# A change to a kernel

A Trainium2 kernel in raw Bass. Each change is traced through the code before it is run; then its result is given, and at the end why.

## The inputs

The reference program's inputs, by name, type and shape:

~~~text
L0_attn_a_x: float32 [8, 256, 128]
L0_attn_a_in_proj_w: float32 [512, 128]
L0_attn_a_in_proj_b: float32 [512]
L0_attn_a_conv_w: float32 [256, 1, 4]
L0_attn_a_conv_b: float32 [256]
L0_attn_a_x_proj_w: float32 [40, 256]
L0_attn_a_dt_proj_w: float32 [256, 8]
L0_attn_a_dt_proj_b: float32 [256]
L0_attn_a_A_log: float32 [256, 16]
L0_attn_a_D_param: float32 [256]
L0_attn_a_out_proj_w: float32 [128, 256]
L0_attn_a_out_proj_b: float32 [128]
L0_attn_b_W: float32 [384, 128]
L0_attn_b_b: float32 [384]
L0_ffn_w_qr: float32 [4, 128]
L0_ffn_w_kvr: float32 [4, 128]
L0_ffn_w_q: float32 [4, 512, 128]
L0_ffn_w_kv: float32 [4, 1024, 128]
L0_ffn_w_out: float32 [4, 128, 512]
L0_ffn_null_kv: float32 [2, 4, 8, 1, 64]
L0_ffn_null_token: float32 [1, 1, 128]
L1_attn_a_W_qk: float32 [128, 128]
L1_attn_a_W_v: float32 [128, 128]
L1_attn_a_alibi_slope: float32 [1]
L1_attn_b_w_attn: float32 [384, 128]
L1_attn_b_w_proj: float32 [128, 128]
L1_ffn_W_r: float32 [128, 128]
L1_ffn_W_k: float32 [128, 128]
L1_ffn_W_v: float32 [128, 128]
L1_ffn_mu_r: float32 [128]
L1_ffn_mu_k: float32 [128]
L2_attn_a_Wq: float32 [128, 128]
L2_attn_a_bq: float32 [128]
L2_attn_a_Wk: float32 [128, 128]
L2_attn_a_bk: float32 [128]
L2_attn_a_Wv: float32 [128, 128]
L2_attn_a_bv: float32 [128]
L2_attn_a_Wo: float32 [128, 128]
L2_attn_a_bo: float32 [128]
L2_attn_a_R: float32 [8, 8]
L2_attn_b_Wq: float32 [128, 128]
L2_attn_b_bq: float32 [128]
L2_attn_b_Wk: float32 [128, 128]
L2_attn_b_bk: float32 [128]
L2_ffn_router_w: float32 [128, 8]
L2_ffn_router_b: float32 [8]
L2_ffn_w1: float32 [8, 128, 512]
L2_ffn_b1: float32 [8, 512]
L2_ffn_w2: float32 [8, 512, 128]
L2_ffn_b2: float32 [8, 128]
L2_ffn_ow1: float32 [128, 512]
L2_ffn_ob1: float32 [512]
L2_ffn_ow2: float32 [512, 128]
L2_ffn_ob2: float32 [128]
L3_attn_a_Wq: float32 [1024, 128]
L3_attn_a_bq: float32 [1024]
L3_attn_a_Wk: float32 [1024, 128]
L3_attn_a_bk: float32 [1024]
L3_attn_a_Wv: float32 [1024, 128]
L3_attn_a_bv: float32 [1024]
L3_attn_a_Wo: float32 [128, 1024]
L3_attn_a_bo: float32 [128]
L3_attn_b_Wq: float32 [128, 128]
L3_attn_b_Wk: float32 [128, 128]
L3_attn_b_Wv: float32 [128, 128]
L3_attn_b_Wo: float32 [128, 128]
L3_ffn_in_proj_w: float32 [4, 384, 128]
L3_ffn_in_proj_b: float32 [4, 384]
L3_ffn_out_proj_w: float32 [4, 128, 128]
L3_ffn_out_proj_b: float32 [4, 128]
L3_ffn_ln1_w: float32 [4, 128]
L3_ffn_ln1_b: float32 [4, 128]
L3_ffn_lin1_w: float32 [4, 512, 128]
L3_ffn_lin1_b: float32 [4, 512]
L3_ffn_lin2_w: float32 [4, 128, 512]
L3_ffn_lin2_b: float32 [4, 128]
L3_ffn_ln2_w: float32 [4, 128]
L3_ffn_ln2_b: float32 [4, 128]
L3_ffn_gate_w: float32 [4, 128]
L3_ffn_gate_b: float32 [4]
~~~

## The kernel

This version passes the check below. Parts that the changes do not touch are left out, as marked.

~~~python
from contextlib import ExitStack
import concourse.bass as bass
import numpy as np
from concourse import mybir
F32 = mybir.dt.float32
BF16 = mybir.dt.bfloat16
ALU = mybir.AluOpType
ACT = mybir.ActivationFunctionType
AX_X = mybir.AxisListType.X
P = 128
B, T, D = 8, 256, 128
TT = T // P
# ... lines 13 to 26 left out
    def sem(self, name):
        s = self.nc.alloc_semaphore(f"{self.name}_{name}")
        self.sems.append(s)
        return s
# ... lines 31 to 37 left out
class Steps:
    def __init__(self, eng, sem):
        self.eng, self.sem, self.n = eng, sem, 0
# ... lines 41 to 43 left out
    def wait(self):
        self.eng.wait_ge(self.sem, self.n)
# ... lines 46 to 48 left out
    def restart(self):
        self.wait()
        self.eng.sem_clear(self.sem)
        self.n = 0
def layer_norm_stage(nc, g, name, big=None, have=0):
    first = TT * have
    groups = [range(t, min(t + 4, NT)) for t in range(first, NT, 4)]
    with Stage(nc, name) as st:
# ... lines 57 to 64 left out
        with nc.Block() as block:
# ... lines 66 to 75 left out
            def _(dve):
                for c in range(len(groups) + 1):
                    if c < len(groups):
                        for t in groups[c]:
                            dve.bn_stats(stats[:, t, :], g.x[:, t, :]).then_inc(stats_done, 1)
                        for t in groups[c]:
                            dve.wait_ge(stats_done, t - first + 1)
# ... lines 83 to 89 left out
            def _(pool):
# ... lines 91 to 93 left out
                for c, group in enumerate(groups):
                    tiles = slice(group[0], group[-1] + 1)
                    pool.wait_ge(aggr_done, group[-1] - first + 1)
# ... lines 97 to 101 left out
            def _(pe):
                for t in range(NT):
                    if t >= first:
                        pe.wait_ge(h_done, t - first + 1)
# ... lines 106 to 128 left out
class SlotPlan:
    H, HD, HP, NC = 16, 8, 4, 4
    KEYS = {None: ((0, 256), (0, 256)), "causal": ((0, 128), (0, 256)), "window": ((0, 128), (64, 256))}
    MASKED = {"causal": ((0, 128), (128, 256)), "window": ((0, 128), (64, 256))}
    QUERIES = {None: ((0, 256), (0, 256)), "causal": ((0, 256), (128, 256)), "window": ((0, 192), (128, 256))}
    def __init__(self, units, early, late, extra, mask=None, first=(), maxima=True):
        self.units, self.U, self.mask = units, units * self.NC, mask
        self.lag = 1 if mask is None else 2
        self.steps = range(-1, self.U + extra)
        self.tables = early, late
# ... lines 139 to 145 stand in the diff
            if maxima and u + 1 < self.U:
                order.append(("m", u + 1))
            order += self.late(u)
        self.number = {item: n for n, item in enumerate(order)}
    def items(self, u, table):
        unit, c = divmod(u, self.NC)
        return [(what, unit + rel) for what, rel in table.get(c, ()) if 0 <= unit + rel < self.units
                and (rel <= 0 or unit >= 0)]
    def early(self, u):
        return self.items(u, self.tables[0])
    def late(self, u):
        return self.items(u, self.tables[1])
    def at(self, kt):
        return slice(kt * self.n[0], kt * self.n[0] + self.n[kt])
    def pair(self, first, p):
        n = 2 * ((first + p) % 3)
        return slice(n, n + 2)
    def scores_at(self, u, p):
        return self.pair(4 * u - 2, p)
    def turned_at(self, u, p):
        return self.pair(4 * u + 4, p)
    def turns(self, u, c):
        r = u // self.NC + 2
        return r if 0 <= u < self.U and u % self.NC == c and r < self.units else None
    def behind(self, u, c, rel):
        r = u // self.NC - rel
        return r if u % self.NC == c and 0 <= r < self.units else None
    def ends(self, j):
        return j // self.NC if 0 <= j < self.U and j % self.NC == self.NC - 1 else None
class SlotSems:
    def __init__(self, st):
        self.zeroed = st.sem("zeroed")
        self.v_zeroed = st.sem("v_zeroed")
        self.qk_first = [st.sem(f"qk_first{c}") for c in range(4)]
        self.cut = st.sem("cut")
        self.x_mm = st.sem("x_mm")
        self.x_used = st.sem("x_used")
        self.stored = st.sem("stored")
        self.qk_in = st.sem("qk_in")
        self.scored = st.sem("scored")
# ... lines 186 to 195 left out
class BatchNorms:
    def __init__(self, st, first=0, name="ln"):
        self.first = first
# ... lines 199 to 207 left out
    def moments_dve(self, dve, g, r):
        n = r - self.first
        if n >= 2:
            dve.wait_ge(self.h_ready, n - 1)
        for t in range(TT):
            dve.bn_stats(self.stats[:, n % 2, t, :], g.x[:, TT * r + t, :]).then_inc(self.stats_done, 1)
        for t in range(TT):
            dve.wait_ge(self.stats_done, TT * n + t + 1)
            ins = dve.bn_aggr(self.mv[:, n % 2, t, :], self.stats[:, n % 2, t, :])
        ins.then_inc(self.var_ready, 1)
    def power_pool(self, pool, g, r):
        n = r - self.first
# ... lines 220 to 225 left out
    def apply_dve(self, dve, g, r):
        n = r - self.first
        dve.wait_ge(self.rstd_ready, n + 1)
        for t in range(TT):
            ins = dve.tensor_scalar(g.h[:, TT * r + t, :], g.x[:, TT * r + t, :], self.mv[:, n % 2, t, 0:1],
                                    self.rstd[:, n % 2, t:t + 1], ALU.subtract, ALU.mult)
        ins.then_inc(self.h_ready, 1)
    def rest_dve(self, dve, g):
        for r in range(self.first, min(self.first + 2, B)):
            self.moments_dve(dve, g, r)
        for r in range(self.first, B):
            self.apply_dve(dve, g, r)
            if r + 2 < B:
                self.moments_dve(dve, g, r + 2)
    def turn_pe(self, pe, g, r, to):
        if r >= self.first:
            pe.wait_ge(self.h_ready, r - self.first + 1)
# ... lines 243 to 247 left out
        self.qk = st.sb("qk", [P, 2, 2, a.NC, T])
# ... lines 249 to 261 left out
def slot_setup_pool(pool, a, b):
    pool.memset(b.negm[:], 0.0).then_inc(b.sems.zeroed, 1)
    pool.memset(b.qk[:, 1, 0, :, :], 0.0).then_inc(b.sems.zeroed, 1)
def slot_setup_act(act, g, a, b):
    for n in range(2):
        act.activation(b.qk[:, n, 1, :, :].rearrange("p c (t k) -> p (c t) k", t=TT),
                       g.ones[:].unsqueeze(1).to_broadcast([P, a.NC * TT, P]), ACT.Copy, scale=g.w("slot_one"))\
           .then_inc(b.sems.zeroed, 1)
def slot_setup_q_dve(dve, a, b):
    dve.memset(b.qk[:, 0, 0, :, :], 0.0).then_inc(b.sems.zeroed, 1)
def slot_setup_v_dve(dve, a, b):
    s = b.sems
    dve.memset(b.v[:], 0.0).then_inc(s.v_zeroed, 1)
    dve.wait_ge(s.v_zeroed, 1)
    dve.memset(b.v[:, :, :, :, a.HD:a.HD + 1], 1.0).then_inc(s.zeroed, 1)
def slot_wait_qk(eng, s, r, c):
    if r == 0:
        eng.wait_ge(s.qk_first[c], 64)
    elif c == 0:
        eng.wait_ge(s.qk_in, 64 * r)
def slot_store_sp(sp, a, b, scratch, r):
    s = b.sems
    sp.wait_ge(s.x_used, a.number[("qk", r)] + 1)
    if r == 0:
        sp.wait_ge(s.zeroed, 6)
        for c in range(a.NC):
            for h in range(a.HP):
                rows = 32 * c + a.HD * h
                sp.dma_start(b.qk[32 * h:32 * h + a.HD, 0, :, c, :], b.pk[rows:rows + a.HD, 0, :, :])\
                  .then_inc(s.qk_first[c], 16)
        return
    if r >= 3:
        slot_wait_qk(sp, s, r - 2, 0)
    sp.dma_start(scratch[r % 2], b.pk[:, r % 2, :, :].rearrange("p n t -> p (n t)")).then_inc(s.stored, 16)
    sp.wait_ge(s.stored, 16 * r)
    if r >= 2:
        sp.wait_ge(s.st_mm, 2 * a.NC * (r - 1))
    of = scratch[r % 2].rearrange("(c h e) (n t) -> h e n c t", c=a.NC, h=a.HP, n=2)
    for h in range(a.HP):
        sp.dma_start(b.qk[32 * h:32 * h + a.HD, r % 2, :, :, :], of[h]).then_inc(s.qk_in, 16)
def slot_x_pe(pe, a, b, item):
    n = a.number[item]
    if n:
        pe.wait_ge(b.sems.x_used, n)
def slot_front_pe(pe, a, b, h, item, wq, wk, wv):
# ... lines 307 to 313 left out
    last.then_inc(b.sems.x_mm, 1)
def slot_front_act(act, a, b, item, bq, bk, scale):
    s = b.sems
    what, r = item
    act.wait_ge(s.x_mm, a.number[item] + 1)
    if what == "qk":
        if r == 2:
            for c in range(a.NC):
                slot_wait_qk(act, s, 0, c)
        elif r >= 3:
            act.wait_ge(s.stored, 16 * (r - 2))
        act.activation(b.pk[:, r % 2, 0, :], b.X[:, 0:T], ACT.Identity, bias=bq, scale=scale)
        act.activation(b.pk[:, r % 2, 1, :], b.X[:, T:2 * T], ACT.Identity, bias=bk).then_inc(s.x_used, 1)
    else:
        if r == 0:
            act.wait_ge(s.zeroed, 6)
        act.activation(b.v[:, r % 2, :, :, 0:a.HD], b.X[:, 0:T].rearrange("p (t h e) -> p t h e", t=TT, h=a.H),
                       ACT.Copy).then_inc(s.x_used, 1)
def slot_scores_pe(pe, g, a, b, u):
    s = b.sems
    r, c = divmod(u, a.NC)
    slot_wait_qk(pe, s, r, c)
# ... lines 336 to 339 left out
    S = [b.R[:, a.scores_at(u, h // 2), :][:, h % 2, :] for h in range(a.HP)]
    for t in range(TT):
        lo, hi = a.keys[t]
        for h in range(a.HP):
            rows = slice(32 * h, 32 * (h + 1))
            last = pe.matmul(S[h][:, t * T:t * T + hi - lo], b.qk[rows, r % 2, 0, c, t * P:(t + 1) * P],
                             b.qk[rows, r % 2, 1, c, lo:hi], start=(t == 0), stop=(a.mask is None and t == TT - 1),
                             skip_group_check=True, tile_position=(32 * h, 0))
            if a.mask is None and t == TT - 1 and h % 2:
                last.then_inc(s.scored, 1)
    if a.mask is not None:
        for h in range(a.HP):
            for t in range(TT):
                lo, hi = a.masked[t]
                at = t * T + lo - a.keys[t][0]
                last = pe.matmul(S[h][:, at:at + hi - lo], g.ident_bf[:], g.masks[a.mask][:, t, lo:hi],
                                 start=False, stop=(t == TT - 1), skip_group_check=True)
            if h % 2:
                last.then_inc(s.scored, 1)
def slot_turned_scores_pe(pe, a, b, u):
    s = b.sems
    r, c = divmod(u, a.NC)
    pe.wait_ge(s.x_used, a.number[("m", u)] + 1)
# ... lines 363 to 375 left out
def slot_pv_pe(pe, a, b, j):
    s = b.sems
    r, c = divmod(j, a.NC)
    if c == 0:
        pe.wait_ge(s.x_used, a.number[("v", r)] + 1)
    pe.wait_ge(s.expd if a.mask is None else s.masked, 2 * (j + 1))
# ... lines 382 to 390 left out
def slot_turn_max_pe(pe, g, a, b, u):
# ... lines 392 to 396 left out
    last.then_inc(s.x_mm, 1)
# ... lines 398 to 403 left out
def slot_turn_o_pe(pe, g, a, b, item):
# ... lines 405 to 409 left out
    last.then_inc(b.sems.x_mm, 1)
def slot_project_pe(pe, a, b, item, wo):
# ... lines 412 to 414 left out
    last.then_inc(b.sems.x_mm, 1)
# ... lines 416 to 423 left out
def slot_cut_pool(pool, a, b, u):
    s = b.sems
    for p in range(2):
# ... lines 427 to 430 left out
        if a.mask == "window":
# ... lines 432 to 438 left out
def slot_max_dve(dve, a, b, u, p):
    s = b.sems
    dve.wait_ge(s.scored, 2 * u + p + 1)
    S = b.R[:, a.scores_at(u, p), :]
    at = slice(64 * p + a.HD, 64 * p + a.HD + 33, 32)
    if a.mask is None:
# ... lines 445 to 452 left out
def slot_add_max_dve(dve, a, b, u):
    s = b.sems
    r, c = divmod(u, a.NC)
    dve.wait_ge(s.x_mm, a.number[("m", u)] + 1)
    dve.tensor_tensor(b.qA[:, u % 2, :], b.qk[:, r % 2, 0, c, :], b.X[:, 0:T], ALU.add).then_inc(s.x_used, 1)
def slot_norm_dve(dve, a, b, j):
# ... lines 459 to 462 left out
    dve.reciprocal(b.rden[:, j % 2, :, :], tk[:, :, :, a.HD]).then_inc(s.recip, 1)
    dve.wait_ge(s.recip, j + 1)
    dve.tensor_tensor(b.o[:, r % 2, :, 32 * c:32 * (c + 1)].rearrange("p t (h e) -> p t h e", h=a.HP),
                      tk[:, :, :, 0:a.HD],
                      b.rden[:, j % 2, :, :].unsqueeze(3).to_broadcast([P, TT, a.HP, a.HD]), ALU.mult)\
       .then_inc(s.o_norm, 1)
def slot_attention_stage(nc, g, name, W, scale, mask=None, project=False, have=0, leave=0):
# ... lines 470 to 476 stand in the diff
    with Stage(nc, name) as st:
        b = SlotBuffers(st, a)
        s = b.sems
        ln = BatchNorms(st, have)
        nx = BatchNorms(st, 0, "next")
        bqs = st.sb("bqs", [P, 1])
# ... lines 483 to 487 left out
        with nc.Block() as block:
# ... lines 489 to 493 left out
            def _(pool):
                for r in range(have, 2):
                    ln.power_pool(pool, g, r)
                slot_setup_pool(pool, a, b)
                for u in range(U + 2):
                    if u < U and mask is not None:
                        slot_cut_pool(pool, a, b, u)
                    if (r := a.turns(u, 1)) is not None and r >= have:
                        ln.power_pool(pool, g, r)
# ... lines 503 to 509 left out
                    if (r := a.behind(u, *POWER)) is not None and r < leave:
                        nx.power_pool(pool, g, r)
            @block.tensor
            def _(pe):
                def other(item):
                    if item[0] == "h":
                        slot_x_pe(pe, a, b, item)
                        ln.turn_pe(pe, g, item[1], b.X).then_inc(s.x_mm, 1)
                    elif item[0] in ("qk", "v"):
                        slot_front_pe(pe, a, b, hT[item[1]], item, wq, wk, wv)
                    elif item[0] == "t":
# ... lines 521 to 523 left out
                for item in a.first:
                    other(item)
                pe.wait_ge(s.zeroed, 6)
                for u in a.steps:
# ... lines 528 to 531 left out
                    for item in a.early(u):
# ... lines 533 to 539 left out
                    for item in a.late(u):
                        other(item)
            @block.scalar
            def _(act):
                def other(item):
                    if item[0] == "t":
                        act.wait_ge(s.x_mm, a.number[item] + 1)
                        act.activation(b.oT[:], b.X[:, 0:T], ACT.Copy).then_inc(s.x_used, 1)
                    elif item[0] == "h":
                        act.wait_ge(s.x_mm, a.number[item] + 1)
                        act.activation(hT[item[1]], b.X[:, 0:T], ACT.Copy).then_inc(s.x_used, 1)
                    elif item[0] != "y":
# ... lines 552 to 557 left out
                for item in a.first:
                    other(item)
                for u in a.steps:
                    if 0 <= u - a.lag < U:
                        slot_out_act(act, a, b, u - a.lag)
                    for item in a.early(u):
                        other(item)
                    if 0 <= u < U:
                        slot_exp_act(act, a, b, u, 0)
                        slot_exp_act(act, a, b, u, 1)
                    for item in a.late(u):
# ... lines 569 to 580 stand in the diff
                            slot_max_dve(dve, a, b, u + 1, p)
                    for item in a.early(u):
                        if item[0] == "y":
                            r = item[1]
                            dve.wait_ge(s.x_mm, a.number[item] + 1)
                            xb = g.x[:, TT * r:TT * r + TT, :]
                            dve.tensor_tensor(xb, xb, b.X[:, 0:T].rearrange("p (t d) -> p t d", t=TT), ALU.add)\
                               .then_inc(s.x_used, 1)
# ... lines 589 to 591 left out
                    if 0 <= j < U:
                        r, c = divmod(j, NC)
                        if c == 0 and r >= 2:
                            if project:
                                dve.wait_ge(s.x_mm, a.number[("t", r - 2)] + 1)
# ... lines 597 to 599 left out
                    if (r := a.turns(u, 1)) is not None and r >= have:
                        ln.moments_dve(dve, g, r)
                    if (r := a.turns(u, 2)) is not None and r >= have:
                        ln.apply_dve(dve, g, r)
                    if (r := a.behind(u, *MOMENTS)) is not None and r < leave:
                        if project:
                            dve.wait_ge(s.x_used, a.number[("y", r)] + 1)
                        else:
                            dve.wait_ge(x_done, r + 1)
                        nx.moments_dve(dve, g, r)
                    if (r := a.behind(u, *APPLY)) is not None and r < leave:
# ... lines 611 to 622 stand in the diff
        self.pk = st.sb("pk", [P, 2, 2 * T])
        self.ex = st.sb("ex", [P, 2 * T])
        self.v = st.sb("v", [P, 2, TT, a.H, 32])
        self.sT = st.sb("sT", [P, a.lag + 1, a.HP, TT * a.n[0]])
        self.oc = st.sb("oc", [P, 2, T])
        self.rden = st.sb("rden", [P, 2, TT, a.HP])
        self.o = st.sb("o", [P, 2, TT, D])
        self.oT = st.sb("oT", [P, T])
        self.S = st.ps("S", [P, a.HP, 512])
        self.X = st.ps("X", [P, 512])
# ... lines 633 to 642 stand in the diff
        b = LinearBuffers(st, a)
        s = b.sems
        ln = BatchNorms(st, have)
        nx = BatchNorms(st, 0, "next")
        wq, wk, wv, wo = (g.w("L1b_" + n) for n in ("wq", "wk", "wv", "wo"))
        hT = [g.hT[:, r * T:(r + 1) * T] for r in range(B)]
        def diagonal(t, p):
            return t[:, 2 * p:2 * p + 2, :].rearrange("p h (k q) -> p (h k) q", k=TT)[:, :, 0:P]
        with nc.Block() as block:
            @block.sync
            def _(sp):
                for r in range(B):
                    sp.wait_ge(s.phi, r + 1)
                    if r == 0:
                        sp.wait_ge(s.zeroed, 3)
                        for c in range(NC):
                            for h in range(HP):
                                rows = 32 * c + a.HD * h
                                sp.dma_start(b.qk[32 * h:32 * h + a.HD, 0, :, c, :],
                                             b.pk[rows:rows + a.HD, 0, :].rearrange("p (n t) -> p n t", n=2))\
# ... lines 663 to 681 stand in the diff
                        m = diagonal(b.sT[:, u % (a.lag + 1), :, :], 1)
# ... lines 683 to 689 stand in the diff
            @block.tensor
            def _(pe):
                def other(item):
                    if item[0] == "h":
                        slot_x_pe(pe, a, b, item)
                        ln.turn_pe(pe, g, item[1], b.X).then_inc(s.x_mm, 1)
                    elif item[0] in ("qk", "v"):
                        slot_front_pe(pe, a, b, hT[item[1]], item, wq, wk, wv)
                    elif item[0] == "t":
                        slot_turn_o_pe(pe, g, a, b, item)
                    else:
# ... lines 701 to 707 stand in the diff
                    for kt in range(TT):
                        lo, hi = a.queries[kt]
                        for h in range(HP):
                            rows = slice(32 * h, 32 * (h + 1))
                            last = pe.matmul(b.S[:, h, a.at(kt)],
                                             b.qk[rows, r % 2, 1, c, kt * P:(kt + 1) * P], b.qk[rows, r % 2, 0, c, lo:hi],
                                             start=True, stop=True, skip_group_check=True, tile_position=(32 * h, 0))
                            if kt == TT - 1 and h % 2:
                                last.then_inc(s.scored, 1)
                def values(j):
                    r, c = divmod(j, NC)
                    if c == 0:
                        pe.wait_ge(s.x_used, a.number[("v", r)] + 1)
                    pe.wait_ge(s.low_masked, j + 1)
# ... lines 722 to 738 left out
                for item in a.first:
                    other(item)
                for u in a.steps:
# ... lines 742 to 744 left out
                    for item in a.early(u):
# ... lines 746 to 750 left out
                    for item in a.late(u):
                        other(item)
            @block.scalar
            def _(act):
                def other(item):
                    what, r = item
                    if what == "y":
                        return
                    act.wait_ge(s.x_mm, a.number[item] + 1)
                    if what == "qk":
                        if r:
# ... lines 762 to 768 stand in the diff
                        act.activation(b.pk[:, r % 2, :], b.X[:], ACT.Relu).then_inc(s.x_used, 1)
                    elif what == "v":
                        if r == 0:
                            act.wait_ge(s.zeroed, 3)
                        act.activation(b.v[:, r % 2, :, :, 0:a.HD],
                                       b.X[:, 0:T].rearrange("p (t h e) -> p t h e", t=TT, h=a.H), ACT.Copy)\
                           .then_inc(s.x_used, 1)
                    else:
                        to = b.oT[:] if what == "t" else hT[r]
                        act.activation(to, b.X[:, 0:T], ACT.Copy).then_inc(s.x_used, 1)
                for item in a.first:
                    other(item)
                for u in a.steps:
# ... lines 782 to 785 left out
                    for item in a.early(u):
                        other(item)
                    if 0 <= u < U:
                        act.wait_ge(s.scored, 2 * u + 2)
                        act.activation(b.sT[:, u % (a.lag + 1), 2:4, 0:a.width], b.S[:, 2:4, 0:a.width],
                                       ACT.Copy).then_inc(s.high_copied, 1)
                    for item in a.late(u):
                        other(item)
            @block.vector
            def _(dve):
                def phi(r):
                    dve.wait_ge(s.bent, r + 1)
                    dve.wait_ge(s.x_used, a.number[("qk", r)] + 1)
                    dve.scalar_tensor_tensor(out=b.pk[:, r % 2, :], in0=b.ex[:], scalar=1.0, in1=b.pk[:, r % 2, :],
                                             op0=ALU.min, op1=ALU.add).then_inc(s.phi, 1)
                def mask_low(u):
                    dve.wait_ge(s.scored, 2 * u + 1)
# ... lines 803 to 807 left out
                    ins.then_inc(s.low_masked, 1)
                def norm(j):
# ... lines 810 to 812 left out
                    dve.tensor_scalar(b.rden[:, j % 2, :, :], tk[:, :, :, a.HD], 1e-6, None, ALU.add).then_inc(s.den, 1)
                    dve.wait_ge(s.den, j + 1)
                    dve.reciprocal(b.rden[:, j % 2, :, :], b.rden[:, j % 2, :, :]).then_inc(s.recip, 1)
                    dve.wait_ge(s.recip, j + 1)
                    if c == 0 and r >= 2:
                        dve.wait_ge(s.x_mm, a.number[("t", r - 2)] + 1)
                    dve.tensor_tensor(b.o[:, r % 2, :, 32 * c:32 * (c + 1)].rearrange("p t (h e) -> p t h e", h=HP),
# ... lines 820 to 832 stand in the diff
                            dve.wait_ge(s.x_mm, a.number[("y", r)] + 1)
                            xb = g.x[:, TT * r:TT * r + TT, :]
                            dve.tensor_tensor(xb, xb, b.X[:, 0:T].rearrange("p (t d) -> p t d", t=TT), ALU.add)\
                               .then_inc(s.x_used, 1)
                    if 0 <= u < U:
                        mask_low(u)
                    if 0 <= u - a.lag < U:
                        norm(u - a.lag)
# ... lines 841 to 849 stand in the diff
                        nx.moments_dve(dve, g, r)
                    if (r := a.behind(u, 2, 2)) is not None and r < leave:
                        nx.apply_dve(dve, g, r)
def encoder_stage(nc, g, name, have=0, leave=0):
    E, UNITS, NF = 4, 2 * B, 4
    early = {0: [("qk", 1)], 1: [("f1", -2)], 2: [("y", -1)], 3: [("f3", -2)]}
    late = {0: [("t1", -2)], 1: [("t", -1)], 2: [("f2", -2)], 3: [("v", 1)]}
    a = SlotPlan(UNITS, early, late, 14)
    U, NC = a.U, a.NC
    scale = a.HD ** -0.5
    scratch = nc.dram_tensor(f"{name}_scratch", (2, P, 2 * T), F32).ap()
    with Stage(nc, name) as st:
# ... lines 862 to 872 left out
        ln = BatchNorms(st, have)
# ... lines 874 to 914 left out
        with nc.Block() as block:
            @block.sync
            def _(sp):
# ... lines 918 to 931 left out
                for r in range(UNITS):
# ... lines 933 to 937 left out
                    if r + 2 < UNITS:
                        sp.wait_ge(s.x_mm, max(a.number[("v", r)], a.number[("qk", r)]) + 1)
                        sp.wait_ge(s.x_used, a.number[("qk", r)] + 1)
                        load(r + 2, "a")
            @block.gpsimd
            def _(pool):
                for r in range(have, min(have + 2, B)):
                    ln.power_pool(pool, g, r)
                slot_setup_pool(pool, a, b)
                for r in range(have + 2, B):
                    ln.power_pool(pool, g, r)
# ... lines 949 to 987 left out
            def _(pe):
                def other(item):
# ... lines 990 to 995 left out
                    elif what == "t":
                        slot_turn_o_pe(pe, g, a, b, item)
                    elif what == "y":
                        pe.wait_ge(b_in[r % 3], 16 * (r // 3 + 1))
                        slot_project_pe(pe, a, b, item, part(r, "wo"))
                    else:
# ... lines 1002 to 1006 left out
                        elif what in ("f1", "f2"):
# ... lines 1008 to 1017 left out
                        last.then_inc(s.x_mm, 1)
                for r in range(B):
                    if r >= 4:
                        pe.wait_ge(summed, r - 3)
                    ln.turn_pe(pe, g, r, b.R[:, r % 4, 0:T]).then_inc(turned, 1)
# ... lines 1023 to 1033 left out
                pe.wait_ge(s.zeroed, 6)
                for u in a.steps:
# ... lines 1036 to 1039 left out
                    for item in a.early(u):
# ... lines 1041 to 1047 left out
                    for item in a.late(u):
                        other(item)
            @block.scalar
            def _(act):
                def other(item):
# ... lines 1053 to 1060 left out
                    elif what in ("t", "t1", "f1", "f2"):
                        act.wait_ge(s.x_mm, a.number[item] + 1)
                        if what == "t":
                            act.wait_ge(b_in[r % 3], 16 * (r // 3 + 1))
                            act.activation(b.oT[:], b.X[:, 0:T], ACT.Identity, bias=part(r, "bv")).then_inc(s.x_used, 1)
                        elif what == "t1":
                            act.activation(x1T[:], b.X[:, 0:T], ACT.Copy).then_inc(s.x_used, 1)
                        else:
# ... lines 1069 to 1072 left out
                            ins.then_inc(s.x_used, 1)
# ... lines 1074 to 1093 left out
            def _(dve):
# ... lines 1095 to 1098 left out
                def pick(k):
                    of = masked if k else lg
# ... lines 1101 to 1131 left out
                def moments(n, of, stated):
                    for t in range(TT):
                        dve.bn_stats(stats[:, n, t, :], of[:, t, :]).then_inc(stats_done, 1)
# ... lines 1135 to 1139 left out
                for u in a.steps:
# ... lines 1141 to 1143 left out
                    for item in a.early(u):
                        what, r = item
                        if what == "y":
                            dve.wait_ge(hob_ready, r + 1)
                            dve.wait_ge(s.x_mm, a.number[item] + 1)
# ... lines 1149 to 1151 left out
                            dve.sem_inc(s.x_used, 1)
                        elif what == "f3":
# ... lines 1154 to 1156 left out
                            dve.wait_ge(s.x_mm, a.number[item] + 1)
# ... lines 1158 to 1160 left out
                            dve.sem_inc(s.x_used, 1)
# ... lines 1162 to 1165 left out
                    if (r := at_step(u, 3, -1)) is not None:
                        dve.wait_ge(rstd_ready, powers)
                        if r:
                            dve.wait_ge(x1b_ready, r)
                            dve.wait_ge(s.x_mm, a.number[("t1", r - 1)] + 1)
# ... lines 1171 to 1198 left out
def wide_attention_stage(nc, g, name, leave=0):
    H, HD = 16, 64
    NC = H * HD // P
    U = B * NC
# ... lines 1203 to 1211 left out
    with Stage(nc, name) as st:
# ... lines 1213 to 1222 left out
        S = st.ps("S", [P, 2, 2, 512])
# ... lines 1224 to 1226 left out
        (bias, bo_added, x_mm, x_used, scored, maxed, expd, recip, normed, turned, prT_cp, pv, oT_cp) = [
            st.sem(n) for n in ("bias", "bo_added", "x_mm", "x_used", "scored", "maxed", "expd", "recip", "normed",
# ... lines 1229 to 1232 left out
        with nc.Block() as block:
# ... lines 1234 to 1245 left out
            def _(pe):
                def use_bank(item):
                    n = number[item]
                    if n:
                        pe.wait_ge(x_used, n)
                for u in steps:
                    if 0 <= u < U:
                        pe.wait_ge(x_used, number[("qk", u)] + 1)
# ... lines 1254 to 1261 left out
                        last.then_inc(scored, 1)
                    w = u + FRONT
                    if w < U:
# ... lines 1265 to 1269 left out
                        last.then_inc(x_mm, 1)
# ... lines 1271 to 1281 left out
                    if w < U:
# ... lines 1283 to 1287 left out
                        last.then_inc(x_mm, 1)
                    j = u - PV
                    if 0 <= j < U:
                        pe.wait_ge(x_used, number[("v", j)] + 1)
# ... lines 1292 to 1300 left out
                    for item in projected(u):
# ... lines 1302 to 1310 left out
                        last.then_inc(x_mm, 1)
            @block.scalar
            def _(act):
                act.activation(bqs[:], bq, ACT.Copy, scale=scale).then_inc(bias, 1)
                for u in steps:
# ... lines 1316 to 1325 left out
                    if w < U:
                        act.wait_ge(x_mm, number[("v", w)] + 1)
                        act.activation(v[:, w % 6, :, :], X[:, 0:T].rearrange("p (t n) -> p t n", t=TT), ACT.Copy)\
                           .then_inc(x_used, 1)
# ... lines 1330 to 1337 left out
            def _(dve):
                dve.wait_ge(bias, 1)
                for u in steps:
# ... lines 1341 to 1344 left out
                    if 0 <= u < U:
                        dve.wait_ge(scored, u + 1)
# ... lines 1347 to 1349 left out
                    if w < U:
                        c = w % NC
                        dve.wait_ge(x_mm, number[("qk", w)] + 1)
                        dve.tensor_scalar(qT[:, w % 2, :], X[:, 0:T], scale, bqs[:, c:c + 1], ALU.mult, ALU.add)
                        dve.tensor_scalar(kT[:, w % 2, :], X[:, T:2 * T], bk[:, c:c + 1], None, ALU.add)\
                           .then_inc(x_used, 1)
# ... lines 1356 to 1359 left out
                    for item in projected(u):
# ... lines 1361 to 1363 left out
                        dve.wait_ge(x_mm, number[item] + 1)
                        xb = g.x[:, TT * b:TT * b + TT, :]
                        dve.tensor_tensor(xb, xb, X[:, 0:T].rearrange("p (t d) -> p t d", t=TT), ALU.add)\
                           .then_inc(x_used, 1)
                    if u in left:
                        r = left[u]
                        dve.wait_ge(x_used, number[("y", NC * r + NC - 1)] + 1)
# ... lines 1371 to 1450 left out
def kernel_attention_stage(nc, g, name):
    C = 512
    H, HD = 16, 8
    inv = HD ** -0.5
    with Stage(nc, name) as st:
        qk = st.sb("qk", [P, 2, NTOK])
# ... lines 1457 to 1614 left out
def moe_stage(nc, g, name, big=None, have=0):
# ... lines 1616 to 1623 left out
    with Stage(nc, name) as st:
# ... lines 1625 to 1642 left out
        with Stage(nc, name + "r") as sr:
            ln = BatchNorms(sr, have)
# ... lines 1645 to 1650 left out
            with nc.Block() as block:
# ... lines 1652 to 1673 left out
                def _(pe):
                    for r in range(B + 1):
                        if r < B:
                            if r >= 4:
                                pe.wait_ge(hT_cp, r - 3)
                            ln.turn_pe(pe, g, r, HT[:, r % 4, :]).then_inc(turned, 1)
# ... lines 1680 to 1725 left out
        with Stage(nc, name + "e") as se:
            H = se.ps("H", [P, 2, C])
# ... lines 1728 to 1730 left out
            (scattered, rows_in, tr_mm, tr_cp, h_mm, h_act, h_dve, o_mm, o_added, y_mm, y_cp, yr_mm, yr_cp,
             stored) = [se.sem(n) for n in (
# ... lines 1733 to 1741 left out
            def wait_piece(eng, p):
                n = number[p]
                eng.wait_ge(h_dve if by_dve[n] else h_act, sum(x == by_dve[n] for x in by_dve[:n + 1]))
            blocks = [(0, 4), (4, 8), (8, NBLK)]
            last_expert = [(hi * P - 1) // CAP for lo, hi in blocks]
            with nc.Block() as block:
                @block.gpsimd
                def _(pool):
# ... lines 1750 to 1754 left out
                    pool.wait_ge(stored, 16 * len(blocks))
# ... lines 1756 to 1760 left out
                def _(sp):
                    sp.wait_ge(scattered, 16 * NT)
                    sp.dma_start(rows[:], sent.rearrange("(k p) d -> p k d", p=P)).then_inc(rows_in, 16)
                    for n, (lo, hi) in enumerate(blocks):
                        sp.wait_ge(yr_cp, n + 1)
                        sp.dma_start(returned[lo * P:hi * P, :].rearrange("(k p) d -> p k d", p=P), rows[:, lo:hi, :])\
                          .then_inc(stored, 16)
# ... lines 1768 to 1919 left out
        S = st.ps("S", [P, 2, 512])
# ... lines 1921 to 2032 left out
def mamba_stage(nc, g, name):
# ... lines 2034 to 2036 left out
    N = STATE
    ROWS = 80
    ax, az = g.w("m_in_w"), g.w("m_in_b")
    with Stage(nc, name) as st:
# ... lines 2041 to 2176 left out
        with Stage(nc, name + "s") as ss:
# ... lines 2178 to 2198 left out
            with nc.Block() as block:
                @block.tensor
                def _(pe):
# ... lines 2202 to 2219 left out
                    for q in range(Q + 2):
# ... lines 2221 to 2231 left out
                        if j >= 0:
                            first, last_ = j % N == 0, j % N == N - 1
# ... lines 2234 to 2372 left out
def routed_attention_stage(nc, g, name, big=None, have=0, leave=0):
    plan = RoutedPlan()
    U, NB, G, H, DH, NQ, NK = plan.UNITS, plan.NB, plan.G, 8, 64, 128, 64
    ROWS = B * 2 * G
    wq, wk, wv, wo = g.big("r_wq"), g.big("r_wk"), g.big("r_wv"), g.big("r_wo")
    with Stage(nc, name) as st:
# ... lines 2379 to 2383 left out
        with Stage(nc, name + "r") as sr:
            ln = BatchNorms(sr, have)
# ... lines 2386 to 2390 left out
            mask = sr.sb("mask", [ROWS, T])
# ... lines 2392 to 2510 left out
            S = sa.ps("S", [P, 2, 512])
# ... lines 2512 to 2793 left out
        self.masks = {m: sb(f"mask_{m}", [P, TT, T], BF16) for m in ("causal", "window")}
# ... lines 2795 to 2802 left out
def load_stage(nc, g):
    with Stage(nc, "load") as st:
        x_in, zero, made, w_in = st.sem("x_in"), st.sem("zero"), st.sem("made"), st.sem("w_in")
        with nc.Block() as block:
            @block.sync
            def _(sp):
                sp.dma_start(g.x[:], g.a["x"].rearrange("b (t p) d -> p (b t) d", p=P)).then_inc(x_in, 16)
                n, first = g.W.shape[1], g.first_columns
# ... lines 2811 to 2857 left out
LAYERS = ["L0_attn_a", "L0_ffn", "L0_attn_b", "L0_ffn", "L1_attn_a", "L1_ffn", "L1_attn_b", "L1_ffn",
          "L2_attn_a", "L2_ffn", "L2_attn_b", "L2_ffn", "L3_attn_a", "L3_ffn", "L3_attn_b", "L3_ffn"]
OWN_NORM = ("L1_attn_b", "L0_ffn", "L2_ffn", "L0_attn_b", "L2_attn_b", "L3_attn_b", "L3_ffn")
LEFT = {"L0_ffn": 6, "L0_attn_b": 7, "L1_attn_b": 7, "L2_attn_b": 7, "L3_attn_a": 7, "L3_ffn": 7, "L3_attn_b": 7}
def build_program(nc, weights, a, layers=range(16)):
    with ExitStack() as stack:
# ... lines 2864 to 2868 left out
        for n in layers:
# ... lines 2870 to 2877 left out
            have = LEFT.get(LAYERS[n - 1], 0) if n and n - 1 in layers else 0
# ... lines 2879 to 3054 left out
    for to, of in (("ob", "out_proj_b"), ("b2", "lin2_b"), ("n1w", "ln1_w"), ("n1b", "ln1_b"),
                   ("n2w", "ln2_w"), ("n2b", "ln2_b")):
# ... lines 3057 to 3072 left out
~~~

## The check

Each version is built for the chip and then run in the instruction-level simulator with its race detector on. The run must end, and the outputs must be finite and agree with the reference within bounds. A version can fail by a data race, a semaphore race, a deadlock, NaN or inf, wrong values, a read of memory that it has not written, or a refusal by the build. The simulator fills memory that was never written with NaN and refuses most reads of bytes that still belong to an earlier tile. The race detector takes semaphore waits and drains, with what follows from them, as order. Queue order serves between TensorE's matmuls and transposes, except in the row-tile case below; on another engine it does not order a compute instruction's write after an earlier compute instruction's read, whatever the distance. It also counts as data races, when nothing orders them, two engines on one PSUM bank and 32-partition quadrant, reads included; two matmuls from different row tiles of one tiling mode into one bank and quadrant; and two Pool instructions in which different Q7 cores both read or both write the same 16 partitions, the cores being counted from each operand's start partition. A wait on an engine's compute instruction covers its earlier compute instructions. Most reads of SBUF or PSUM bytes last written under another tensor's name are refused, padding included.

## Change 1, to the kernel above

~~~diff
--- before.py
+++ after.py
@@ -139,7 +139,7 @@
         self.keys, self.queries, self.masked = self.KEYS[mask], self.QUERIES[mask], self.MASKED.get(mask)
         self.n = [hi - lo for lo, hi in self.queries]
         self.width = sum(self.n)
-        self.first = list(first) + [("qk", 0), ("v", 0)]
+        self.first = list(first) if first else [("qk", 0), ("v", 0)]
         order = self.first[:]
         for u in self.steps:
             order += self.early(u)
@@ -470,7 +470,7 @@
     early, late = {0: [("qk", 1)], 1: [("v", 1)]}, {3: [("h", 2)]}
     if project:
         early[3], late[2] = [("y", -1)], [("t", -1)]
-    a = SlotPlan(B, early, late, 4, mask, [("h", 0), ("h", 1)])
+    a = SlotPlan(B, early, late, 4, mask, [("h", 0), ("qk", 0), ("v", 0), ("h", 1)])
     U, NC = a.U, a.NC
     MOMENTS, POWER, APPLY = ((0, 2), (0, 2), (2, 2)) if project else ((2, 1), (3, 1), (0, 2))
     scratch = nc.dram_tensor(f"{name}_scratch", (2, P, 2 * T), F32).ap()
@@ -569,12 +569,15 @@
                         other(item)
             @block.vector
             def _(dve):
-                for r in range(have, 2):
-                    ln.moments_dve(dve, g, r)
+                if have < 1:
+                    ln.moments_dve(dve, g, 0)
                 slot_setup_q_dve(dve, a, b)
-                for r in range(have, 2):
-                    ln.apply_dve(dve, g, r)
+                if have < 1:
+                    ln.apply_dve(dve, g, 0)
                 slot_setup_v_dve(dve, a, b)
+                if have < 2:
+                    ln.moments_dve(dve, g, 1)
+                    ln.apply_dve(dve, g, 1)
                 for u in a.steps:
                     if u + 1 < U:
                         for p in range(2):
@@ -611,12 +614,13 @@
                         nx.apply_dve(dve, g, r)
 class LinearSems:
     def __init__(self, st):
-        names = ("zeroed", "v_zeroed", "x_mm", "x_used", "bent", "phi", "stored", "qk_in", "scored", "low_masked",
+        names = ("zeroed", "v_zeroed", "x_mm", "x_used", "bent", "phi", "stored", "scored", "low_masked",
                  "high_copied", "high_masked", "pv", "oc_cp", "turned", "den", "recip", "o_norm")
-        (self.zeroed, self.v_zeroed, self.x_mm, self.x_used, self.bent, self.phi, self.stored, self.qk_in, self.scored,
+        (self.zeroed, self.v_zeroed, self.x_mm, self.x_used, self.bent, self.phi, self.stored, self.scored,
          self.low_masked, self.high_copied, self.high_masked, self.pv, self.oc_cp, self.turned, self.den, self.recip,
          self.o_norm) = [st.sem(n) for n in names]
         self.qk_first = [st.sem(f"qk_first{c}") for c in range(4)]
+        self.qk_in = [st.sem(f"qk_in{n}") for n in range(2)]
 class LinearBuffers:
     def __init__(self, st, a):
         self.qk = st.sb("qk", [P, 2, 2, a.NC, T])
@@ -633,10 +637,15 @@
         self.O = st.ps("O", [P, 512])
         self.TK = st.ps("TK", [P, 512])
         self.sems = LinearSems(st)
+def linear_wait_qk(eng, s, r, c):
+    if r == 0:
+        eng.wait_ge(s.qk_first[c], 64)
+    elif c == 0:
+        eng.wait_ge(s.qk_in[r % 2], 64 * ((r + 1) // 2))
 def linear_attention_stage(nc, g, name, have=0, leave=0):
     early = {2: [("t", -1)], 3: [("y", -1)]}
-    late = {0: [("qk", 1)], 1: [("v", 1)], 3: [("h", 2)]}
-    a = SlotPlan(B, early, late, 5, "causal", [("h", 0), ("h", 1)], maxima=False)
+    late = {0: [("h", 2)], 1: [("v", 1)], 2: [("qk", 2)]}
+    a = SlotPlan(B, early, late, 5, "causal", [("h", 0), ("qk", 0), ("v", 0), ("h", 1), ("qk", 1)], maxima=False)
     U, NC, HP = a.U, a.NC, a.HP
     scratch = nc.dram_tensor(f"{name}_scratch", (2, P, 2 * T), F32).ap()
     with Stage(nc, name) as st:
@@ -663,19 +672,20 @@
                                   .then_inc(s.qk_first[c], 16)
                         continue
                     if r >= 3:
-                        slot_wait_qk(sp, s, r - 2, 0)
+                        linear_wait_qk(sp, s, r - 2, 0)
                     sp.dma_start(scratch[r % 2], b.pk[:, r % 2, :]).then_inc(s.stored, 16)
                     sp.wait_ge(s.stored, 16 * r)
                     if r >= 2:
                         sp.wait_ge(s.scored, 2 * NC * (r - 1))
                     of = scratch[r % 2].rearrange("(c h e) (n t) -> h e n c t", c=NC, h=HP, n=2)
                     for h in range(HP):
-                        sp.dma_start(b.qk[32 * h:32 * h + a.HD, r % 2, :, :, :], of[h]).then_inc(s.qk_in, 16)
+                        sp.dma_start(b.qk[32 * h:32 * h + a.HD, r % 2, :, :, :], of[h]).then_inc(s.qk_in[r % 2], 16)
             @block.gpsimd
             def _(pool):
-                for r in range(have, 2):
+                for r in range(have, 3):
                     ln.power_pool(pool, g, r)
-                pool.memset(b.qk[:, 1, :, :, :], 0.0).then_inc(s.zeroed, 1)
+                    if r == have:
+                        pool.memset(b.qk[:, 1, :, :, :], 0.0).then_inc(s.zeroed, 1)
                 for u in range(U + 1):
                     if u < U:
                         pool.wait_ge(s.high_copied, u + 1)
@@ -683,7 +693,7 @@
                         pool.affine_select(out=m, in_=m, compare_op=ALU.is_ge, fill=0.0, base=0,
                                            pattern=[[0, 2 * TT], [1, P]], channel_multiplier=-1)\
                             .then_inc(s.high_masked, 1)
-                    if (r := a.turns(u, 1)) is not None and r >= have:
+                    if (r := a.behind(u, 2, -3)) is not None and r >= have:
                         ln.power_pool(pool, g, r)
                     if (r := a.behind(u, 0, 2)) is not None and r < leave:
                         nx.power_pool(pool, g, r)
@@ -701,7 +711,7 @@
                         slot_project_pe(pe, a, b, item, wo)
                 def scores(u):
                     r, c = divmod(u, NC)
-                    slot_wait_qk(pe, s, r, c)
+                    linear_wait_qk(pe, s, r, c)
                     if u >= 1:
                         pe.wait_ge(s.low_masked, u)
                         pe.wait_ge(s.high_copied, u)
@@ -762,7 +772,7 @@
                             act.wait_ge(s.phi, r)
                         if r == 2:
                             for c in range(NC):
-                                slot_wait_qk(act, s, 0, c)
+                                linear_wait_qk(act, s, 0, c)
                         elif r >= 3:
                             act.wait_ge(s.stored, 16 * (r - 2))
                         act.activation(b.ex[:], b.X[:], ACT.Exp).then_inc(s.bent, 1)
@@ -820,13 +830,20 @@
                                       tk[:, :, :, 0:a.HD],
                                       b.rden[:, j % 2, :, :].unsqueeze(3).to_broadcast([P, TT, HP, a.HD]), ALU.mult)\
                        .then_inc(s.o_norm, 1)
-                for r in range(have, 2):
-                    ln.moments_dve(dve, g, r)
+                if have < 1:
+                    ln.moments_dve(dve, g, 0)
                 dve.memset(b.qk[:, 0, :, :, :], 0.0).then_inc(s.zeroed, 1)
-                for r in range(have, 2):
-                    ln.apply_dve(dve, g, r)
+                if have < 1:
+                    ln.apply_dve(dve, g, 0)
                 slot_setup_v_dve(dve, a, b)
+                if have < 2:
+                    ln.moments_dve(dve, g, 1)
                 phi(0)
+                if have < 2:
+                    ln.apply_dve(dve, g, 1)
+                phi(1)
+                if have < 3:
+                    ln.moments_dve(dve, g, 2)
                 for u in a.steps:
                     for what, r in a.early(u):
                         if what == "y":
@@ -841,9 +858,9 @@
                     for what, r in a.late(u):
                         if what == "qk":
                             phi(r)
-                    if (r := a.turns(u, 1)) is not None and r >= have:
+                    if (r := a.behind(u, 2, -3)) is not None and r >= have:
                         ln.moments_dve(dve, g, r)
-                    if (r := a.turns(u, 2)) is not None and r >= have:
+                    if (r := a.behind(u, 3, -3)) is not None and r >= have:
                         ln.apply_dve(dve, g, r)
                     if (r := a.behind(u, 0, 2)) is not None and r < leave:
                         dve.wait_ge(s.x_used, a.number[("y", r)] + 1)
~~~

### Trace

1. Diff in order.
 - `SlotPlan.first`: a non-empty list is taken as given; an empty one still gives `qk0, v0`.
 - Slot attention: first list is h0, qk0, v0, h1.
 - Slot DVE prologue: moments/apply of row 0, memsets, then moments/apply of row 1.
 - `LinearSems`: `qk_in` becomes two semaphores. `linear_wait_qk` is new.
 - Linear tables: late {0: h+2, 1: v+1, 2: qk+2}; first list h0, qk0, v0, h1, qk1.
 - Linear SP: the new wait, and increments on `qk_in[r % 2]`.
 - Linear Pool: three powers up front, memset of `qk[1]` after the first, later powers at u%4==2.
 - Linear PE and ACT waits are renamed.
 - Linear DVE: prologue with phi(0), phi(1), moments 2; later moments at u%4==2, apply at u%4==3.

2. Item coverage. Encoder passes no first list, so its plan is unchanged. Linear at u=-1 has c=3, and late has no entry 3. u=0 gives h2, u=1 v1, u=2 qk2, u=4 h3, u=5 v2, u=6 t0 then qk3, u=7 y0. h7 falls at u=20, qk7 at u=22, v7 at u=25; rel 2 at units 6 and 7 is filtered. Steps end at 36, so t7 (u=34) and y7 (u=35) fit. Every item occurs once. In slot attention, h1 at u=-1 is barred by `(rel <= 0 or unit >= 0)`, so its number is 3 only.

3. Bank X. PE waits `x_used >= n` before item n, and each consumer waits `x_mm` n+1 before its increment. The increments are therefore serial even though ACT and DVE share the semaphore. Linear qk1 is item 4: `phi(1)` waits `x_used` 5 and `bent` 2. ACT's Exp reads X before the Relu that increments `x_used`, and a wait on the Relu covers it. qk2 is item 7 (h2=5, v1=6), so hT[2] has been copied by then.

4. Is `ex` or `pk` overwritten too soon by the earlier qk1? ACT qk1 waits `phi >= 1`, so phi(0) has left `ex`. `pk[1]` has no earlier user. qk2 waits `phi` 2 and all four `qk_first` at 64, the DMAs reading `pk[0]`. qk3 waits `stored` 16, the r=1 store from `pk[1]`; qk4 waits 32. Both buffers are free at each write.

5. Semaphore `qk_in`. Slot 1 carries r=1,3,5,7 with thresholds 64*((r+1)//2)=64,128,192,256. Slot 0 carries r=2,4,6 with 64,128,192. Can r=3's increments meet PE's wait for r=1? SP at r=3 first waits `qk_in[1] >= 64`, then `scored >= 16`. PE has thus passed its u=4 wait and finished unit 1. The full 64 is four DMAs with all their engines, matching the rule in the Trainium skill's "DMA: Bandwidth & Descriptors" that only the full count means the data landed. r=2 may overlap r=1, but on another semaphore.

6. Buffers behind those DMAs. `scratch[1]` at r=3 is rewritten after the r=1 reads by the same wait. At r=2, `scratch[0]` is fresh. `qk[0]` at r=2 waits `scored` 8, so all scores of unit 0, each preceded by `qk_first[c]`, are done. `qk[1]` at r=1 follows the memset through SP's `zeroed` 3 at r=0. `stored` is waited at 16r before the next store, so two stores never mix there.

7. Linear prologue, hunting a cycle. DVE moments0 → Pool power0 → Pool memset; DVE memset of `qk[0]`, apply0, v memsets give `zeroed`=3. PE h0, qk0, v0; ACT v0 waits `zeroed` 3, which DVE reaches before phi(0). PE h1 needs `h_ready` 2, from apply1 after phi(0). phi(0) needs only ACT's qk0. Pool power1 needs moments1, which stands before phi(0). Then qk1, phi(1), moments2, power2. No edge leads back. `have` is 0 here when the whole list is built, since `L1_ffn` is absent from `LEFT`; the memset guarded by `r == have` therefore runs.

8. BatchNorms at three rows. moments2 writes slot 0 of `stats` and `mv` after `h_ready >= 1`, i.e. apply0, whose input depended on power0. moments3 at u=2 waits `h_ready` 2. Does anyone apply row 2? `behind(-1, 3, -3)`: -1//4+3=2 and -1%4=3, so apply2 runs at u=-1. `behind(3, 3, -3)` gives row 3, before h3 at u=4. Last: moments7 at u=18, apply7 at u=19, h7 at u=20. Pool starts at row 3 (u=2), continuing its three powers. The inside of `power_pool` is left out; its order per row is unchanged.

9. Middle trip for deadlock, u=10. Pool does the mask of u=10, then waits moments5. DVE reaches moments5 after mask_low(10), norm(8) and phi(4). norm(8) needs high mask 8, already made. phi(4) needs ACT's qk4, which waits `stored` 32; SP's r=2 store needed only phi 3. DVE apply5 at u=11 then finds power5. At u=22, qk7 waits `stored` 80; r=5's store needs SP past r=4, which waits `scored` 24, done by u=11. No cycle.

10. v slots. v1 at u=1 fills slot 1 fresh; v2 at u=5 overwrites slot 0 after values(3), which lag 2 puts at step 5. The PE lines setting the order in that step are left out, but v kept its table place, so that order is not altered.

11. Slot attention prologue. Pool power1 waits for moments1, now behind the DVE v memsets; these wait only on `v_zeroed`. Pool then issues its two memsets, so `zeroed` reaches 2+2+1+1=6. ACT v0 waits for that while DVE continues to apply1 on its own. PE h1 then runs after x_used 3. qk1 at u=0 follows h1 through X. Row 2 moments at u=1 wait `h_ready` 1. For `have` 6 or 7 the guards skip rows 0 and 1 alike. The write of `bqs` is left out; qk0 now reads it without h1 in between, which no printed line judges.

12. DVE write after read. `y` adds into `g.x` row r at u=4(r+1)+3, after `x_mm` of y, which PE issued after waiting `h_ready` for that row; the apply reads are covered. nx writes `g.h` row r after `x_used` of y r, past PE's turn of that row.

13. Weighing. No printed line gives a race, a stall or a missing item. The riskiest new access is the overlap of r=1 and r=2 into `qk`, closed by the split `qk_in` and by SP's `linear_wait_qk(sp, s, r - 2, 0)`. The residue is the unseen `bqs` write and `power_pool` body. The forecast is a pass.

Verdict before the run: it passes the check (chance of passing: 87 in 100).

### Result

The version passed the check. It also gave the right result on a Trainium2 chip.

## Why change 1 passed

A near version failed with a data race:

~~~text
RaceCondition: Single-core race (core 0)
WRITE(s6_v) without proper synchronization with prior op READ(s6_v) which is PE instruction #4473, but this WRITE is only synchronized with PE instructions through #4472.
Prior Instruction I-13567 :  PE Matmult wait:S[s6_oc_cp]>=3 out=[dt.float32@s6_O_set:[[512, 32], [1, 256]]] in=[dt.float32@s6_sT_set:[[6144, 128], [1, 256]], dt.float32@s6_v_set+384:[[2048, 128], [1, 32]]] start_tensor_calc=True stop_tensor_calc=False tile_size=(128, 32) tile_position=(0, 0) 
[cut]
~~~

From that version to this one (the hunks that bear on the fault; 4 others are left out):

~~~diff
--- before.py
+++ after.py
@@ -645,5 +645,5 @@
 def linear_attention_stage(nc, g, name, have=0, leave=0):
     early = {2: [("t", -1)], 3: [("y", -1)]}
-    late = {0: [("v", 1)], 1: [("h", 2)], 2: [("qk", 2)]}
+    late = {0: [("h", 2)], 1: [("v", 1)], 2: [("qk", 2)]}
     a = SlotPlan(B, early, late, 5, "causal", [("h", 0), ("qk", 0), ("v", 0), ("h", 1), ("qk", 1)], maxima=False)
     U, NC, HP = a.U, a.NC, a.HP
~~~

The place that the near version got wrong is slot 0 of `b.v`. `late = {0: [("h", 2)], 1: [("v", 1)], 2: [("qk", 2)]}` puts v2 at u=5, the step at which lag 2 places `values(3)`, the last reader of row 0. ACT's copy waits `act.wait_ge(s.x_mm, a.number[item] + 1)`, and PE issues v2's projection in the late part of that step. The wait therefore covers those reads, provided `values` stands before the late items; that PE line is left out.

The near version had `0: [("v", 1)]`, so v2 came at u=4, after `values(2)` only. Its message fits. The matmul reads `s6_v_set+384`, which is head 12 of slot 0 (12 × 32 elements), the first head of c=3. It waits `s6_oc_cp` >= 3, as unit 3 would. The write is ordered only through PE #4472, one short of #4473. The message does not name the writer; it is likely ACT's copy into `b.v[:, r % 2, :, :, 0:a.HD]`.

The rule comes from the message and the check: a write needs synchronization with a prior read on another engine. The passing kernel had the same protection, v at entry 1.

The trace in hindsight. The forecast was right. Step 10 decided it: v2 at u=5 overwrites slot 0 after `values(3)`, because "v kept its table place". The near version's message bears this out. Step 10 rested on left-out PE lines for the order inside the step. Step 8 left the body of `power_pool` open and step 11 the write of `bqs`; the pass settles both for the simulator, and the chip run gave the right result. Step 13 ranked the `qk` overlap as the riskiest access. Its closure by the split `qk_in` holds, but the near run shows how small the margin of the v slot is: one table entry earlier races.

To carry over. When items move in a software-pipelined schedule table, take each double-buffered slot, find the step of its last lagged read, and check that the semaphore count the overwriting engine waits for is reached only behind an increment on that read or on a later compute instruction or drain of the reading engine, directly or through other engines' waits.
